# A change to a kernel

A Trainium2 kernel in raw Bass. Each change is traced through the code before it is run; then its result is given, and at the end why.

## The inputs

From the reference program:

~~~python
kernel_name = 'mk_lm_tower_d1_tok_ids512_r4_9efc51'
~~~

The reference program's inputs, by name, type and shape:

~~~text
x: int32 [32, 128]
itok_BS_0_21: int32 [32, 128]
L0_tok_W_embed: float32 [22, 128]
L0_tok_W_proj: float32 [128, 128]
L0_tok_b_proj: float32 [128]
L0_tok_W_gap: float32 [256]
L0_tok_b_gap: float32 [1]
L0_attn_Wq: float32 [8, 16]
L0_attn_Wk: float32 [8, 16]
L0_attn_Wv: float32 [8, 16, 16]
L0_attn_Wm: float32 [128, 128]
L0_ffn_Wg: float32 [128, 8]
L0_ffn_W: float32 [8, 128, 512]
L0_ffn_V: float32 [8, 128, 512]
L0_ffn_W2: float32 [8, 512, 128]
~~~

## The kernel

This version passes the check below. Parts that the changes do not touch are left out, as marked.

~~~python
import concourse.bass as bass
from concourse import mybir
from contextlib import ExitStack
def tower(nc, tok_x, tok_y, we_t, w_proj, b_proj, w_gap, b_gap, iota66, wqk_pl, wv_bd, w_m, w_g, w_up, v_up, w_down,
          eye, below, head_mask, row_consts, rank8, region0, out):
    f32 = mybir.dt.float32
    i32 = mybir.dt.int32
    ALU = mybir.AluOpType
    ACT = mybir.ActivationFunctionType
    AX = mybir.AxisListType
    NB, T, E = 32, 128, 128
    NV = we_t.shape[1]
    H = T // 2
# ... lines 14 to 21 stand in the diff
    ctx = ExitStack()
    with ctx:
        def sb(name, shape, dt=f32):
            return ctx.enter_context(nc.sbuf_tensor(name, shape, dt))
        def pb(name, shape, dt=f32):
            return ctx.enter_context(nc.psum_tensor(name, shape, dt))
        def sem(name):
# ... lines 29 to 35 stand in the diff
        NH, HD = 8, 16
        NQ = NB // 4
        TILES = 2 * NB * T // 128 + NX
        ROW = E + 2
        EPS = 1e-5
        xd_dram = nc.dram_tensor("xd_dram", (NX * REG + 128, ROW), f32).ap()
        y_dram = nc.dram_tensor("y_dram", (2 * NB * T, E), f32).ap()
        fr, bf16 = mybir.dt.float32r, mybir.dt.bfloat16
        V3 = 3 * NV
        wet_sb = sb("wet_sb", [E, NV])
        wproj_sb = sb("wproj_sb", [E, E])
        bproj_sb = sb("bproj_sb", [E, 1])
# ... lines 48 to 55 stand in the diff
        wqk_hi = sb("wqk_hi", [E, 4, 128], fr)
        wqk_lo = sb("wqk_lo", [E, 4, 128], fr)
        wm_hi = sb("wm_hi", [E, E], fr)
        wm_lo = sb("wm_lo", [E, E], fr)
        wg_sb = sb("wg_sb", [E, NX])
        eye_sb = sb("eye_sb", [128, 128])
# ... lines 62 to 67 left out
        run = sb("run", [128, NB + 1, NX])
        tokf = sb("tokf", [128, 2, NB])
        padt = sb("padt", [128, ROW])
        tili = sb("tili", [128, 4, TILES + 8], i32)
        tl = sb("tl", [128, 4, NX])
        ps = pb("ps", [128, 8, 512])
# ... lines 74 to 113 stand in the diff
        wdn = sb("wdn", [128, NX, FC, 2, E], fr)
        def parts_of(c):
            kind, e = c // NX, c % NX
            staged = stage[c % 2][:]
            if kind == 2:
                return wdn[:, e, :, 0, :], wdn[:, e, :, 1, :], staged.rearrange("p (c n) -> p c n", n=E)
            hi, lo = ((wup_hi, wup_lo), (vup_hi, vup_lo))[kind]
            return hi[:, e, :], lo[:, e, :], staged
# ... lines 122 to 128 left out
        on = [sb(f"on{k}", [T, 4, T]) for k in range(2)]
# ... lines 130 to 155 left out
        first = sb("first", [128, 4])
# ... lines 157 to 160 left out
        slot = sb("slot", [128, NQ, 2, 4], i32)
# ... lines 162 to 172 left out
        dest = sb("dest", [128, 4], i32)
# ... lines 174 to 183 left out
        s_cnt = sem("s_cnt")
        s_small = sem("s_small")
        s_smallv = sem("s_smallv")
        s_gyp = sem("s_gyp")
        s_gy = sem("s_gy")
        s_thp = sem("s_thp")
# ... lines 190 to 198 stand in the diff
        s_diff = sem("s_diff")
        s_coef = sem("s_coef")
        s_lnrow = sem("s_lnrow")
# ... lines 202 to 210 stand in the diff
        s_tokx = sem("s_tokx")
        s_thw = [sem(f"s_thw{c}") for c in range(BLKS)]
        s_xntl = sem("s_xntl")
        s_ontl = sem("s_ontl")
# ... lines 215 to 283 left out
        block = ctx.enter_context(nc.Block())
        def need(eng, s, n):
            if n > 0:
                eng.wait_ge(s, n)
        def shifted(t, row, rows, second):
            a = t[:, row:row + rows, 0:H]
            return bass.AP(tensor=a.tensor, offset=a.offset, ap=[a.ap[0], [H + 1, rows], [1, second], [1, H]])
# ... lines 291 to 301 stand in the diff
                piece(n + ahead)
        def quad(piece, n, ahead):
            if (n + ahead) % 4 == 0 and 0 <= n + ahead < NB:
                piece((n + ahead) // 4)
        def pta(n):
            return n + (n + 1) // 2
        def ptd(n):
            return n // 2
        def at_tile(k):
            return slice(k, k + 1) if isinstance(k, int) else bass.ds(k, 1)
# ... lines 312 to 317 stand in the diff
            sp.dma_start(tokx[:], tok_x.partition_broadcast(V3)).then_inc(s_tokx, 16)
            sp.wait_ge(s_thf, NQ)
            sp.wait_ge(s_thr, NQ)
            for c in range(BLKS):
                lo, hi = c * ROWS, min((c + 1) * ROWS, T)
                sp.dma_start(th_dram[0][:, lo:hi, :].rearrange("b i j -> i b j"), thf[lo:hi, :, :]).then_inc(s_thw[c], 16)
                sp.dma_start(th_dram[1][:, T - hi:T - lo, :].rearrange("b i j -> i b j"),
                             thr[T - hi:T - lo, :, :]).then_inc(s_thw[c], 16)
                sp.wait_ge(s_thw[c], 32)
                sp.wait_ge(s_cnt, 2)
                for h in range(2):
# ... lines 329 to 349 stand in the diff
                need(sp, s_e2, q - 1)
                b = slice(4 * q, 4 * q + 4)
                sp.dma_start(h0q[q % 3][:], l_dram[0, b].rearrange("b i j -> i b j")).then_inc(s_ldq[q], 16)
                sp.dma_start(lbq[q % 2][:], l_dram[1, b].rearrange("b i j -> i b j")).then_inc(s_ldq[q], 16)
            def load_weights(c):
                kind, e = c // NX, c % NX
                need(sp, s_whi, c - 1)
                need(sp, s_wlo, c - 1)
# ... lines 358 to 369 left out
            for e in range(NX):
                row = sp.value_load(tili[0:1, 2, e:e + 1], min_val=0, max_val=NX * REG)
                sp.dma_start(xd_dram[bass.ds(row, 128), :], padt[:]).then_inc(s_padw, 16)
# ... lines 373 to 378 left out
            def load(k, c):
                row = sp.value_load(tili[0:1, 0, bass.ds(k, 1)] if not isinstance(k, int) else tili[0:1, 0, k:k + 1],
# ... lines 381 to 384 left out
                sp.dma_start(xrow[c], xd_dram[bass.ds(row, 128), :]).then_inc(s_xr[c], 16)
# ... lines 386 to 392 left out
            for q in range(NQ):
                b = slice(4 * q, 4 * q + 4)
# ... lines 395 to 397 left out
            for q in range(NQ):
                b = slice(4 * q, 4 * q + 4)
# ... lines 400 to 403 left out
        def _(pe):
            def three(dst, a, b, first=True, last=True):
                nc.tensor.matmul(dst, a[0], b[0], start=first, stop=False)
                nc.tensor.matmul(dst, a[0], b[1], start=False, stop=False)
                return nc.tensor.matmul(dst, a[1], b[0], start=False, stop=last)
            pe.wait_ge(s_in, 16 * 6)
            nc.tensor.matmul(ps[:, 0, 0:NV], wproj_sb[:], wet_sb[:], start=True, stop=True).then_inc(s_small, 1)
            pe.wait_ge(s_smallv, 1)
            nc.tensor.matmul(ps[0:NV, 1, 0:NV], zt[:], zt[:], start=True, stop=True)
            nc.tensor.matmul(ps[0:NV, 2, 0:2], zt[:], wgap_sb[:], start=True, stop=True).then_inc(s_small, 1)
            pe.wait_ge(s_smallv, 2)
            pe.wait_ge(s_ohy, 1)
            for q in range(NQ):
                nc.tensor.matmul(ps[0:V3, q, :], gpart[:, :, :].rearrange("p k v -> p (k v)"), ohy[:, 512 * q:512 * q + 512],
                                 start=True, stop=True).then_inc(s_gyp, 1)
            pe.wait_ge(s_oh, 1)
            for q in range(NQ):
                pe.wait_ge(s_gy, q + 1)
                for k in range(4):
                    b = 4 * q + k
                    m = nc.tensor.matmul(ps[:, q, T * k:T * k + T], ohx[:, b * T:b * T + T], gy[:, b * T:b * T + T],
                                         start=True, stop=True)
                m.then_inc(s_thp, 1)
            pe.wait_ge(s_cnt, 3)
            pe.wait_ge(s_thf, 1)
            pe.wait_ge(s_thr, 1)
            pe.wait_ge(s_const, 16 * 10)
            pe.wait_ge(s_thf, 2)
            pe.wait_ge(s_thr, 2)
            nc.tensor.matmul(ps[:, 1, 0:E], raw_v[:], raw_m[:], start=True, stop=True)
# ... lines 434 to 439 stand in the diff
                for k in range(4):
                    m = nc.tensor.transpose(ps[:, 0, T * k:T * k + T], xn[q % 2][:, k, :], eye_sb[:])
                m.then_inc(s_xntp, 1)
            def project(q):
# ... lines 444 to 446 left out
                need(pe, s_msk, q - 4)
                for k in range(4):
                    c = slice(T * k, T * k + T)
# ... lines 450 to 452 left out
            def distances(n):
                q, k = n // 4, n % 4
                g = slice(32 * k, 32 * k + 32)
                pe.wait_ge(s_qk, q + 1)
                need(pe, s_sq, n)
                need(pe, s_mn, n)
# ... lines 459 to 462 left out
            def turn_and_attend(n):
                turned = n - 1
                q, k = turned // 4, turned % 4
                if n < NB:
                    pe.wait_ge(s_p, n + 1)
                    need(pe, s_pta, pta(n))
                    need(pe, s_ptd, ptd(n))
                if n > 0:
                    need(pe, s_pta, pta(n))
                    need(pe, s_ptd, ptd(n))
                    pe.wait_ge(s_va, q + 1)
                    need(pe, s_on, turned)
                for h in range(NH):
                    if n < NB:
                        last = nc.tensor.transpose(ps[:, 5 + h // 4, T * (h % 4):T * (h % 4) + T],
                                                   sq[n % 3][:, T * h:T * h + T], eye_sb[:])
                        if h == NH - 1:
                            last.then_inc(s_ptp, 1)
# ... lines 481 to 486 left out
            def turn_heads(q):
# ... lines 488 to 490 left out
                need(pe, s_x3t, q - 1)
                for k in range(4):
                    m = nc.tensor.transpose(ps[:, 0, T * k:T * k + T], on[q % 2][:, k, :], eye_sb[:])
# ... lines 494 to 539 left out
            def column(k, c):
# ... lines 541 to 544 left out
                nc.tensor.transpose(ps[:, 0, 0:T], xrow[c][:, 0:E], eye_sb[:]).then_inc(s_xcp, 1)
# ... lines 546 to 554 left out
            def turn(k, c):
# ... lines 556 to 559 left out
                for n in range(FC):
                    m = nc.tensor.transpose(ps[:, 5 + 2 * (c % 2), T * n:T * n + T], hid[c % 2][:, T * n:T * n + T],
                                            eye_sb[:])
                m.then_inc(s_htp, 1)
            def down(k, c, e):
# ... lines 565 to 568 left out
                for n in range(FC):
                    b = slice(T * n, T * n + T)
                    low = [hidt_lo[c % 2][:, b], wdn[:, bass.ds(e, 1), n, 0, :].rearrange("p e n -> p (e n)")]
                    both = wdn[:, bass.ds(e, 1), n, :, :].rearrange("p e j n -> p (e j n)")
# ... lines 573 to 585 left out
            def pe_tiles(first, count):
                places = range(count)
                expert = {0: expert_of(first)}
                for n in places:
                    k, c = first + n, n % 4
# ... lines 591 to 608 left out
        def _(act):
            for dst, src in ((wet_sb[:], we_t), (wproj_sb[:], w_proj), (bproj_sb[:], b_proj),
                             (wgap_sb[:], w_gap), (bgap_sb[:], b_gap), (iota_sb[:], iota66)):
                act.dma_start(dst, src).then_inc(s_in, 16)
            for dst, src in ((raw_qk[:], wqk_pl.rearrange("g e c -> e g c")), (raw_v[:], wv_bd), (raw_m[:], w_m),
# ... lines 614 to 619 stand in the diff
            for q in range(8):
                act.wait_ge(s_thp, q + 1)
                nc.scalar.activation(thf[:, 4 * q:4 * q + 4, :],
                                     ps[:, q, :].rearrange("p (b j) -> p b j", j=T), ACT.Copy).then_inc(s_thf, 1)
            act.wait_ge(s_const, 16 * 10)
            nc.scalar.activation(wqk_hi[:], raw_qk[:], ACT.Copy)
            nc.scalar.activation(below_sb[:], raw_below[:], ACT.Copy)
# ... lines 627 to 663 stand in the diff
                act.wait_ge(s_lnv, k)
                nc.scalar.activation(r1[:, c, 0:n, :], lnv[:, c, 0:n, :], ACT.Exp, scale=-0.5).then_inc(s_root, 1)
            rounds = [0]
            def posterior(q):
                act.wait_ge(s_e2, q + 1)
                nc.scalar.activation(h0q[q % 3][:], h0q[q % 3][:], ACT.Exp).then_inc(s_h0, 1)
# ... lines 670 to 675 left out
            def tokens_high(q):
                act.wait_ge(s_xntp, q + 1)
                need(act, s_qkp, q - 1)
                nc.scalar.activation(xnt_hi[q % 2][:], ps[:, 0, :], ACT.Copy).then_inc(s_xnt, 1)
            def values(q):
                need(act, s_o, 4 * q - 4)
                act.wait_ge(s_xn, q + 1)
                nc.scalar.activation(va[q % 2][:, :, :, 0:HD], xn[q % 2][:].rearrange("p b (h d) -> p b h d", d=HD),
                                     ACT.Copy).then_inc(s_va, 1)
            def qk_high(q):
                act.wait_ge(s_qkp, q + 1)
                need(act, s_qk, q)
                nc.scalar.activation(qk_hi[:], ps[:, 2, 0:T], ACT.Copy).then_inc(s_qkh, 1)
            def square(n):
                act.wait_ge(s_mn, n + 1)
                need(act, s_ptp, n - 2)
                nc.scalar.activation(sq[n % 3][:], ps[:, 3:5, :].rearrange("p a n -> p (a n)"),
                                     ACT.Square).then_inc(s_sq, 1)
            def exponentials(n):
                act.wait_ge(s_sub, n + 1)
                nc.scalar.activation(sq[n % 3][:], sq[n % 3][:], ACT.Exp, scale=-1.0 / HD ** 0.5).then_inc(s_p, 1)
            def turned(n):
                act.wait_ge(s_ptp, n + 1)
                need(act, s_o, n - 1)
                nc.scalar.activation(pt[n % 2][:, 0:512], ps[:, 5, :], ACT.Copy).then_inc(s_pta, 1)
                if n % 2 == 0:
                    nc.scalar.activation(pt[n % 2][:, 512:1024], ps[:, 6, :], ACT.Copy).then_inc(s_pta, 1)
            def heads_high(q):
                act.wait_ge(s_ontp, q + 1)
                need(act, s_rp, q)
                nc.scalar.activation(ont_hi[:], ps[:, 0, :], ACT.Copy).then_inc(s_ont, 1)
            def copy_inputs(q):
                act.wait_ge(s_x3, q + 1)
                need(act, s_sent, q - 1)
                nc.scalar.activation(pay[q % 2][:, :, 1, 0:E], pay[q % 2][:, :, 0, 0:E], ACT.Copy).then_inc(s_x3c, 1)
            def inputs(q):
                act.wait_ge(s_x3tp, q + 1)
                need(act, s_lgp, q)
                nc.scalar.activation(x3t[:], ps[:, 0, :], ACT.Copy).then_inc(s_x3t, 1)
            def gates(q):
                act.wait_ge(s_df, q + 1)
                nc.scalar.activation(gate[:, 1, :], gate[:, 0, :], ACT.Exp).then_inc(s_ex, 1)
            def weights_high(c):
                hi, _, staged = parts_of(c)
                act.wait_ge(s_stage[c % 2], 16 * (c // 2 + 1))
                nc.scalar.activation(hi, staged, ACT.Copy).then_inc(s_whi, 1)
# ... lines 722 to 737 left out
            def columns(k, c):
# ... lines 739 to 741 left out
                nc.scalar.activation(xcol_hi[c % 2], ps[:, 0, 0:T], ACT.Copy).then_inc(s_xc, 1)
# ... lines 743 to 747 left out
            def hidden_high(k, c):
# ... lines 749 to 751 left out
                nc.scalar.activation(hidt_hi[c % 2][:], ps[:, 5 + 2 * (c % 2), :], ACT.Copy).then_inc(s_ht, 1)
            def gated_low(k, c):
# ... lines 754 to 757 left out
                nc.scalar.activation(ylow[c % 2], ps[:, 6, E:2 * E], ACT.Copy,
                                     scale=rowgate[:, c:c + 1]).then_inc(s_ylow, 1)
# ... lines 760 to 777 left out
        def _(pool):
            pool.memset(padt[:], 0.0).then_inc(s_pad0, 1)
            pool.wait_ge(s_pad0, 1)
            pool.memset(padt[:, E:E + 1], float(2 * NB * T)).then_inc(s_pad0, 1)
            pool.iota(tili[:, 3, 0:TILES], [[1, TILES]], base=0, channel_multiplier=0)
# ... lines 783 to 815 stand in the diff
                m = mn[:, n % 3, :]
                v = sq[n % 3][:].rearrange("p (h s) -> p h s", s=T)
                pool.wait_ge(s_sq, n + 1)
                pool.tensor_tensor(v, v, bass.AP(tensor=m.tensor, offset=m.offset, ap=[m.ap[0], [1, NH], [0, T]]),
                                   ALU.subtract).then_inc(s_sub, 1)
            def send(q, pairs):
# ... lines 822 to 824 left out
                for k in pairs:
                    for j in range(2):
                        pool.indirect_dma_start(xd_dram, bass.IndirectOffsetOnAxis(slot[:, q, j, k:k + 1], 0),
# ... lines 828 to 832 left out
            def sent(q):
# ... lines 834 to 837 left out
                pool.engine_nop().then_inc(s_sent, 1)
# ... lines 839 to 843 left out
            def scatter(k, c):
# ... lines 845 to 847 left out
                pool.indirect_dma_start(y_dram, bass.IndirectOffsetOnAxis(dest[:, c:c + 1], 0), yrow[c], None,
                                        bounds_check=2 * NB * T - 1, oob_is_err=False).then_inc(s_ys[c], 16)
# ... lines 850 to 853 left out
        def _(dve):
            chain = [0]
            def link(ins):
                chain[0] += 1
                ins.then_inc(s_dv, 1)
                dve.wait_ge(s_dv, chain[0])
            V_ = nc.vector
            dve.wait_ge(s_small, 1)
            V_.tensor_scalar(zt[:], ps[:, 0, 0:NV], bproj_sb[:, 0:1], None, ALU.add).then_inc(s_smallv, 1)
            dve.wait_ge(s_in, 16 * 6)
            dve.wait_ge(s_tok, 16)
            V_.tensor_scalar(ohy[:], toky[:], iota_sb[0:NV, 0:1], None, ALU.is_equal).then_inc(s_ohy, 1)
            dve.wait_ge(s_small, 2)
            V_.tensor_copy(uv[:], ps[0:NV, 2, 0:2])
            link(V_.tensor_copy(gm[:], ps[0:NV, 1, 0:NV]))
            link(V_.tensor_copy(gpart[:, 0, :], gm[:]))
            link(V_.tensor_tensor(gleft[:, 0, :], gm[:], gpart[:, 0, :], ALU.subtract))
            link(V_.tensor_copy(gpart[:, 1, :], gleft[:, 0, :]))
            link(V_.tensor_tensor(gleft[:, 1, :], gleft[:, 0, :], gpart[:, 1, :], ALU.subtract))
# ... lines 873 to 876 left out
            V_.reduce_sum(cnt[:, 1, 0, :], ohy[:, :].rearrange("p (b i) -> p b i", i=T), AX.X).then_inc(s_cnt, 1)
            for q in range(8):
                dve.wait_ge(s_thf, q + 1)
                V_.tensor_copy(thr[:, 4 * q:4 * q + 4, :],
                               ps[:, q, :].rearrange("p (b j) -> p b j", j=T)[:, :, ::-1]).then_inc(s_thr, 1)
            dve.wait_ge(s_oh, 1)
            V_.reduce_sum(cnt[:, 0, 0, :], ohx[0:NV, :].rearrange("p (b i) -> p b i", i=T), AX.X).then_inc(s_cnt, 1)
            dve.wait_ge(s_cnt, 2)
# ... lines 885 to 892 stand in the diff
            dve.wait_ge(s_consts, 2)
# ... lines 894 to 988 stand in the diff
                dve.wait_ge(s_ldq[q], 32)
                link(V_.tensor_tensor(h[:], h[:], thf[:, b, :], ALU.subtract))
                for k in range(4):
                    m = V_.scalar_tensor_tensor(h[:, k, :], h[:, k, :], nvt[:, 4 * q + k:4 * q + k + 1],
                                                lbq[q % 2][:, k, ::-1], ALU.add, ALU.add)
                m.then_inc(s_e2, 1)
            def moments(c, src):
# ... lines 996 to 1001 left out
                m = V_.tensor_scalar(var[:, c, 0, :], mv[:, c, :, 1], EPS, None, ALU.add)
                if c == 0:
                    link(m)
                    m = V_.scalar_tensor_tensor(var[:, 0, 1, :], var[:, 0, 0, :], EPS, mv[:, 0, :, 1], ALU.mult, ALU.add)
                m.then_inc(s_var, 1)
            rounds = [0]
            def inverse_roots(c, n):
# ... lines 1009 to 1011 left out
                link(V_.tensor_tensor(t, r, r, ALU.mult))
                link(V_.tensor_tensor(t, t, y, ALU.mult))
                link(V_.tensor_scalar(t, t, -0.5, 1.5, ALU.mult, ALU.add))
                link(V_.tensor_tensor(r, r, t, ALU.mult))
# ... lines 1016 to 1018 left out
            def first_norms(q):
                h = h0q[q % 3]
                inverse_roots(0, 2)
                for k in range(4):
                    m = V_.tensor_scalar(x1[q % 2][:, k, :], h[:, k, :], mv[:, 0, k, 0:1], r1[:, 0, 0, k:k + 1],
                                         ALU.subtract, ALU.mult)
                link(m)
                need(dve, s_va, q - 1)
                need(dve, s_xntp, q - 1)
                for k in range(4):
                    m = V_.tensor_scalar(xn[q % 2][:, k, :], h[:, k, :], mv[:, 0, k, 0:1], r1[:, 0, 1, k:k + 1],
                                         ALU.subtract, ALU.mult)
                m.then_inc(s_xn, 1)
                V_.tensor_tensor(h1[:, 4 * q:4 * q + 4, :], h[:], x1[q % 2][:], ALU.add).then_inc(s_hx, 1)
            def tokens_low(q):
                dve.wait_ge(s_xnt, q + 1)
                need(dve, s_qkp, q - 1)
                V_.tensor_tensor(xnt_lo[q % 2][:], ps[:, 0, :], xnt_hi[q % 2][:].bitcast(f32),
                                 ALU.subtract).then_inc(s_xntl, 1)
            def queries_keys(q):
                dve.wait_ge(s_qkh, q + 1)
                need(dve, s_d, 4 * q - 4)
# ... lines 1041 to 1044 left out
                V_.tensor_tensor(kx[q % 2][:].rearrange("p (h s) -> p h s", s=T), each(qk_k[:], NH),
                                 over(mask_sb[:], T), ALU.mult).then_inc(s_qk, 1)
            def nearest(n):
# ... lines 1048 to 1051 left out
                V_.tensor_tensor(mn[:, n % 3, :], rc[:, 0, :], rc[:, 0, :], ALU.mult).then_inc(s_mn, 1)
# ... lines 1053 to 1057 left out
            def normalise(n):
# ... lines 1059 to 1063 left out
                V_.tensor_tensor(on[q % 2][:, k, :].rearrange("p (h d) -> p h d", d=HD), o[:, :, 0:HD],
                                 over(rc[:, 1, :], HD), ALU.mult).then_inc(s_on, 1)
            def heads_low(q):
                dve.wait_ge(s_ont, q + 1)
                need(dve, s_rp, q)
                V_.tensor_tensor(ont_lo[:], ps[:, 0, :], ont_hi[:].bitcast(f32), ALU.subtract).then_inc(s_ontl, 1)
            def residual(q):
                dve.wait_ge(s_rp, q + 1)
                b = slice(4 * q, 4 * q + 4)
                V_.tensor_tensor(h1[:, b, :], h1[:, b, :], ps[:, 1, :].rearrange("p (b j) -> p b j", j=T),
                                 ALU.add).then_inc(s_h1, 1)
# ... lines 1075 to 1089 left out
            def choose(q):
# ... lines 1091 to 1095 left out
                V_.tensor_tensor(msk[:], ohk[:, 0], ohk[:, 1], ALU.add).then_inc(s_msk, 1)
                V_.tensor_tensor(gate[:, 0, :], top[:, 1, :], top[:, 0, :], ALU.subtract).then_inc(s_df, 1)
# ... lines 1098 to 1119 left out
            def weights_low(c):
                hi, lo, staged = parts_of(c)
                dve.wait_ge(s_whi, c + 1)
                V_.tensor_tensor(lo, staged, hi.bitcast(f32), ALU.subtract).then_inc(s_wlo, 1)
# ... lines 1124 to 1142 left out
            V_.tensor_copy(tili[:, 2, 0:NX], run[:, NB, :]).then_inc(s_counts, 1)
# ... lines 1144 to 1158 left out
            def hidden(k, c):
# ... lines 1160 to 1163 left out
                V_.tensor_tensor(hid[c % 2], act_up[c % 2], ps[:, 3 + c % 2, :], ALU.mult).then_inc(s_hid, 1)
# ... lines 1165 to 1170 left out
            def column_low(k, c):
# ... lines 1172 to 1174 left out
                V_.tensor_tensor(xcol_lo[c % 2], ps[:, 0, 0:T], xcol_hi[c % 2].bitcast(f32),
                                 ALU.subtract).then_inc(s_xcl, 1)
            def hidden_low(k, c):
# ... lines 1178 to 1180 left out
                V_.tensor_tensor(hidt_lo[c % 2][:], ps[:, 5 + 2 * (c % 2), :], hidt_hi[c % 2][:].bitcast(f32),
                                 ALU.subtract).then_inc(s_htl, 1)
            def gated(k, c):
# ... lines 1184 to 1186 left out
                V_.scalar_tensor_tensor(yrow[c], ps[:, 6, 0:E], rowgate[:, c:c + 1], ylow[c % 2], ALU.mult,
                                        ALU.add).then_inc(s_y, 1)
# ... lines 1189 to 1207 left out
            for q in range(NQ):
                b = slice(4 * q, 4 * q + 4)
                dve.wait_ge(s_yl[q], 32)
                V_.tensor_tensor(h1[:, b, :], h1[:, b, :], ya[q], ALU.add).then_inc(s_fin, 1)
                dve.wait_ge(s_fin, 2 * q + 1)
                V_.tensor_tensor(h1[:, b, :], h1[:, b, :], yb[q], ALU.add).then_inc(s_fin, 1)
# ... lines 1214 to 1265 left out
~~~

## The check

Each version is built for the chip and then run in the instruction-level simulator with its race detector on. The run must end, and the outputs must be finite and agree with the reference within bounds. A version can fail by a data race, a semaphore race, a deadlock, NaN or inf, wrong values, a read of memory that it has not written, or a refusal by the build. The simulator fills memory that was never written with NaN and refuses most reads of bytes that still belong to an earlier tile.

## Change 1, to the kernel above

~~~diff
--- before.py
+++ after.py
@@ -14,8 +14,11 @@
     ROWS = 26
     BLKS = 5
     STEPS = ROWS * BLKS
-    GR = 1
-    NG = ROWS // GR
+    SKEW = 2
+    LAG = 2
+    PART = 4
+    PARTS = -(-ROWS // PART)
+    RT = STEPS + 3
     NEG = -100000000.0
     X0 = 2.0 ** -60
     LNX0 = 60.0 * 0.6931471805599453
@@ -29,7 +32,6 @@
             return ctx.enter_context(nc.semaphore(name))
         th_dram = nc.dram_tensor("th_dram", (2, NB, T, T), f32).ap()
         l_dram = nc.dram_tensor("l_dram", (2, NB, T, T), f32).ap()
-        v_dram = nc.dram_tensor("v_dram", (NB,), f32).ap()
         REG = NB * T + 128
         NX, F = 8, 512
         FC = F // 128
@@ -48,8 +50,7 @@
         wgap_sb = sb("wgap_sb", [E, 2])
         bgap_sb = sb("bgap_sb", [128, 1])
         iota_sb = sb("iota_sb", [V3, 1])
-        gap = sb("gap", [128, 1])
-        vtot = sb("vtot", [128, NB])
+        n2a = sb("n2a", [128, 1])
         nvt = sb("nvt", [128, NB])
         thf = sb("thf", [T, NB, T])
         h1 = thf
@@ -74,40 +75,40 @@
         align = ExitStack()
         def al(name, shape, dt=f32):
             return align.enter_context(nc.sbuf_tensor(name, shape, dt))
-        M = al("M", [128, STEPS + 2, H + 1])
-        X = al("X", [128, STEPS + 2, H + 1])
+        MX = al("MX", [128, 2, RT, H + 1])
+        M, X = MX[:, 0], MX[:, 1]
+        TH = al("TH", [128, STEPS, H + 1])
         C = al("C", [128, 2, H])
-        N = al("N", [128, ROWS, H])
-        first_use = ExitStack()
-        toky = first_use.enter_context(nc.sbuf_tensor("toky", [NV, NB * T], i32))
-        first_use.close()
-        C3 = al("C3", [128, ROWS, 3, H])
         U = al("U", [128, 2, 2, H])
         V = al("V", [128, 2, H])
-        LNX = al("LNX", [128, ROWS, H + 1])
         lrow = al("lrow", [128, H + 1])
+        ledge = al("ledge", [128, 1])
         x0row = al("x0row", [128, H + 1])
         raw_qk = al("raw_qk", [E, 4, 128])
         raw_v = al("raw_v", [E, E])
         raw_m = al("raw_m", [E, E])
         raw_below = al("raw_below", [128, 128])
+        ones_f = al("ones_f", [128, 128])
         tokid = al("tokid", [128, 2, NB], i32)
+        bgap2 = al("bgap2", [128, 1])
         zt = al("zt", [E, NV])
         gm = al("gm", [NV, NV])
         gpart = al("gpart", [NV, 3, NV], bf16)
         gleft = al("gleft", [NV, 2, NV])
         uv = al("uv", [NV, 2])
         cnt = al("cnt", [NV, 2, 4, NB])
+        zdiag = al("zdiag", [128, NB])
+        thr = al("thr", [T, NB, T])
+        gy = al("gy", [V3, NB * T], bf16)
         onehot = ExitStack()
+        toky = onehot.enter_context(nc.sbuf_tensor("toky", [NV, NB * T], i32))
         tokx = onehot.enter_context(nc.sbuf_tensor("tokx", [V3, NB * T], i32))
         ohx = onehot.enter_context(nc.sbuf_tensor("ohx", [V3, NB * T], bf16))
         ohy = onehot.enter_context(nc.sbuf_tensor("ohy", [NV, NB * T], bf16))
-        gy = onehot.enter_context(nc.sbuf_tensor("gy", [V3, NB * T], bf16))
-        onehot.enter_context(nc.sbuf_tensor("gap_to_thr", [128, 2 * STEPS * H - NB * T - 5 * NB * T // 2], f32))
-        thr = onehot.enter_context(nc.sbuf_tensor("thr", [T, NB, T], f32))
         onehot.close()
-        TH = al("TH", [128, STEPS, H])
-        TAS = al("TAS", [128, STEPS, H])
+        N = al("N", [128, ROWS, H])
+        C3 = al("C3", [128, ROWS, 3, H])
+        LNX = al("LNX", [128, 3 * ROWS, H])
         align.close()
         wup_hi, wup_lo, vup_hi, vup_lo = (
             sb(n, [128, NX, F], fr) for n in ("wup_hi", "wup_lo", "vup_hi", "vup_lo"))
@@ -190,9 +191,8 @@
         s_thf = sem("s_thf")
         s_thr = sem("s_thr")
         s_th = [sem(f"s_th{c}") for c in range(BLKS)]
-        s_pad = sem("s_pad")
         s_gap = sem("s_gap")
-        s_tas = sem("s_tas")
+        s_edge = sem("s_edge")
         s_init = sem("s_init")
         s_gauge = sem("s_gauge")
         s_lin = sem("s_lin")
@@ -202,9 +202,10 @@
         s_ren = sem("s_ren")
         s_lnx = sem("s_lnx")
         s_l = sem("s_l")
-        s_lst = sem("s_lst")
-        s_vst = sem("s_vst")
-        s_v = sem("s_v")
+        s_lst = [sem(f"s_lst{c}") for c in range(BLKS)]
+        s_lend = sem("s_lend")
+        s_zd = sem("s_zd")
+        s_zp = sem("s_zp")
         s_e2 = sem("s_e2")
         s_out = sem("s_out")
         s_ohy = sem("s_ohy")
@@ -291,11 +292,33 @@
         def cells(t, s, lo, hi):
             return t[:, s, lo:hi]
         def span(c, h):
-            lo, hi = max(c * ROWS, h), min((c + 1) * ROWS, T + h)
+            lo, hi = max(c * ROWS, SKEW * h), min((c + 1) * ROWS, T + SKEW * h)
             return lo, hi
         def lane_rows(t, d, h, lo, hi):
-            a = t[d, :, lo - h:hi - h, :] if d == 0 else t[d, :, T - (hi - h):T - (lo - h), :][:, ::-1, :]
+            lo, hi = lo - SKEW * h, hi - SKEW * h
+            a = t[d, :, lo:hi, :] if d == 0 else t[d, :, T - hi:T - lo, :][:, ::-1, :]
             return a[:, :, H * h:H * h + H]
+        def slot_of(s):
+            return s % (3 * ROWS)
+        def part_rows(i, c):
+            return i * ROWS + PART * c + 1, i * ROWS + min(PART * c + PART, ROWS) + 1
+        def edge_rows(i, k):
+            of_m = i * ROWS + k + 1 if k <= ROWS - 3 else None
+            of_x = i * ROWS + k - LAG + 1 if 0 <= k - LAG <= ROWS - 3 else None
+            return of_m, of_x
+        m_edge, x_edge, edges = {}, {}, 0
+        for i in range(BLKS):
+            for k in range(ROWS + LAG):
+                of_m, of_x = edge_rows(i, k)
+                if of_m or of_x:
+                    edges += 1
+                if of_m:
+                    m_edge[of_m + SKEW] = edges
+                if of_x:
+                    x_edge[of_x + SKEW] = edges
+            if i < BLKS - 1:
+                edges += 1
+                m_edge[i * ROWS + ROWS + SKEW] = edges
         STEPS_OF_ATTENTION = range(-18, NB + 19)
         def pair(piece, n, ahead):
             if 0 <= n + ahead < NB:
@@ -312,6 +335,7 @@
         def round_of(k, c):
             return 16 * (k // 4 + 1) if isinstance(k, int) else (k - c) * 4 + 16
         CHUNKS = 3 * NX
+        stored = [64] * (BLKS - 1) + [96]
         @block.sync
         def _(sp):
             sp.dma_start(toky[:], tok_y.partition_broadcast(NV)).then_inc(s_tok, 16)
@@ -329,21 +353,27 @@
                     lo, hi = span(c, h)
                     for d in range(2):
                         lane = 64 * h + 32 * d
-                        sp.dma_start(TH[lane:lane + 32, lo:hi, :],
+                        sp.dma_start(TH[lane:lane + 32, lo:hi, 1:H + 1],
                                      lane_rows(th_dram, d, h, lo, hi)).then_inc(s_th[c], 16)
-            for c in range(BLKS):
-                sp.wait_ge(s_l, c + 1)
+            def store_rows(c, first, end):
                 for h in range(2):
                     lo, hi = span(c, h)
+                    lo, hi = max(lo, c * ROWS + first), min(hi, c * ROWS + end)
+                    if lo >= hi:
+                        continue
                     for d in range(2):
                         lane = 64 * h + 32 * d
                         sp.dma_start(lane_rows(l_dram, d, h, lo, hi),
-                                     LNX[lane:lane + 32, lo - c * ROWS:hi - c * ROWS, 1:H + 1]).then_inc(s_lst, 16)
-            sp.dma_start(v_dram.rearrange("(b o) -> b o", o=1),
-                         LNX[64:96, T - (BLKS - 1) * ROWS, H:H + 1]).then_inc(s_vst, 16)
-            sp.wait_ge(s_vst, 16)
-            sp.dma_start(vtot[:, :], v_dram.partition_broadcast(128)).then_inc(s_v, 16)
-            sp.wait_ge(s_lst, 16 * 4 * BLKS)
+                                     LNX[lane:lane + 32, slot_of(lo):slot_of(lo) + hi - lo, :]).then_inc(s_lst[c], 16)
+            for c in range(BLKS - 1):
+                sp.wait_ge(s_l, PARTS * (c + 1))
+                store_rows(c, 0, ROWS)
+            sp.wait_ge(s_l, PARTS * BLKS - 1)
+            store_rows(BLKS - 1, 0, PART * (PARTS - 1))
+            sp.wait_ge(s_lend, 1)
+            store_rows(BLKS - 1, PART * (PARTS - 1), ROWS)
+            for c in range(BLKS):
+                sp.wait_ge(s_lst[c], stored[c])
             def load_quad(q):
                 need(sp, s_hx, q - 2)
                 need(sp, s_xn, q - 2)
@@ -434,6 +464,9 @@
             nc.tensor.matmul(ps[:, 0, 0:1], cnt[:, 0].rearrange("p r b -> p (r b)"), uv[:, 0:1], start=True, stop=False)
             nc.tensor.matmul(ps[:, 0, 0:1], cnt[:, 1].rearrange("p r b -> p (r b)"), uv[:, 1:2],
                              start=False, stop=True).then_inc(s_small, 1)
+            pe.wait_ge(s_zd, 1)
+            pe.wait_ge(s_gap, 1)
+            nc.tensor.matmul(ps[:, 0, 0:NB], ones_f[64:96, :], zdiag[64:96, :], start=True, stop=True).then_inc(s_zp, 1)
             def turn_tokens(q):
                 pe.wait_ge(s_xn, q + 1)
                 need(pe, s_x3t, q - 4)
@@ -614,6 +647,7 @@
                              (wg_sb[:], w_g), (eye_sb[:], eye), (raw_below[:], below), (mask_sb[:], head_mask),
                              (rowc_sb[:], row_consts), (rank8_sb[:], rank8), (region_sb[:], region0)):
                 act.dma_start(dst, src).then_inc(s_const, 16)
+            nc.scalar.preload_act_table_set("natural_log_exp_and_others")
             for q in range(8):
                 act.wait_ge(s_gyp, q + 1)
                 nc.scalar.activation(gy[:, 512 * q:512 * q + 512], ps[0:V3, q, :], ACT.Copy).then_inc(s_gy, 1)
@@ -627,37 +661,52 @@
             act.wait_ge(s_small, 3)
             nc.scalar.activation(wm_hi[:], ps[:, 1, 0:E], ACT.Copy).then_inc(s_wraw, 1)
             act.wait_ge(s_gap, 1)
-            act.wait_ge(s_pad, 1)
-            act.wait_ge(s_cnt, 2)
-            act.wait_ge(s_init, 1)
-            def left_scores(c):
-                act.wait_ge(s_th[c], 64)
-                if c == 2:
-                    for b in range(BLKS):
-                        act.wait_ge(s_thw[b], 32)
-                r = slice(c * ROWS, (c + 1) * ROWS)
-                nc.scalar.activation(TAS[:, r, 0:1], M[:, r, 0:1], ACT.Identity, bias=gap[:, 0:1],
-                                     scale=0.0).then_inc(s_tas, 1)
-                nc.scalar.activation(TAS[:, r, 1:H], TH[:, r, 0:H - 1], ACT.Identity,
-                                     bias=gap[:, 0:1]).then_inc(s_tas, 1)
-            left_scores(0)
-            left_scores(1)
+            act.wait_ge(s_init, 3)
+            def coefficients(s, k):
+                act.wait_ge(s_diff, 2 * s + 1)
+                nc.scalar.activation(C3[:, k, 0, :], C3[:, k, 0, :], ACT.Exp, bias=n2a[:, 0:1]).then_inc(s_coef, 1)
+                act.wait_ge(s_diff, 2 * s + 2)
+                nc.scalar.activation(C3[:, k, 1:3, :], C3[:, k, 1:3, :], ACT.Exp).then_inc(s_coef, 1)
+            def to_right_half(i, k):
+                of_m, of_x = edge_rows(i, k)
+                if of_m:
+                    act.wait_ge(s_gauge, 3 * of_m)
+                if of_x:
+                    act.wait_ge(s_lin, 3 * of_x)
+                if of_m and of_x:
+                    a, b = MX[0:64, 0, of_m, H:H + 1], MX[64:128, 0, of_m + SKEW, 0:1]
+                    apart = (RT - (of_m - of_x)) * (H + 1)
+                    nc.scalar.activation(bass.AP(tensor=b.tensor, offset=b.offset, ap=[b.ap[0], [apart, 2]]),
+                                         bass.AP(tensor=a.tensor, offset=a.offset, ap=[a.ap[0], [apart, 2]]),
+                                         ACT.Copy).then_inc(s_edge, 1)
+                elif of_m:
+                    nc.scalar.activation(M[64:128, of_m + SKEW, 0:1], M[0:64, of_m, H:H + 1], ACT.Copy).then_inc(s_edge, 1)
+                elif of_x:
+                    nc.scalar.activation(X[64:128, of_x + SKEW, 0:1], X[0:64, of_x, H:H + 1], ACT.Copy).then_inc(s_edge, 1)
+            def logs(i, c):
+                first, end = part_rows(i, c)
+                act.wait_ge(s_lin, 3 * (end - 1))
+                if i > 2:
+                    act.wait_ge(s_lst[i - 3], stored[i - 3])
+                at = slot_of(first - 1)
+                nc.scalar.activation(LNX[:, at:at + end - first, :], X[:, first:end, 1:H + 1], ACT.Ln).then_inc(s_lnx, 1)
             for i in range(BLKS):
-                for g in range(NG):
-                    r = slice(GR * g, GR * g + GR)
-                    act.wait_ge(s_diff, i * (2 * NG) + 2 * g + 1)
-                    nc.scalar.activation(C3[:, r, 0, :], C3[:, r, 0, :], ACT.Exp).then_inc(s_coef, 1)
-                    act.wait_ge(s_diff, i * (2 * NG) + 2 * g + 2)
-                    nc.scalar.activation(C3[:, r, 1:3, :], C3[:, r, 1:3, :], ACT.Exp,
-                                         bias=gap[:, 0:1]).then_inc(s_coef, 1)
-                act.wait_ge(s_lin, i * (4 * ROWS) + 4 * ROWS - 1)
-                nc.scalar.activation(lrow[:, :], cells(X, i * ROWS + ROWS, 0, H + 1), ACT.Ln).then_inc(s_lnrow, 1)
-                act.wait_ge(s_ren, i * 2 + 4)
-                need(act, s_lst, i * 64)
-                nc.scalar.activation(LNX[:, :, :], X[:, bass.ds(i * ROWS + 1, ROWS), :], ACT.Ln).then_inc(s_lnx, 1)
-                if i + 2 < BLKS:
-                    left_scores(i + 2)
-            nc.scalar.preload_act_table_set("natural_log_exp_and_others")
+                last = i * ROWS + ROWS
+                for k in range(ROWS + LAG):
+                    if k < ROWS:
+                        coefficients(i * ROWS + k, k)
+                    to_right_half(i, k)
+                    done = k - LAG + 1
+                    if done > 0 and done % PART == 0:
+                        logs(i, done // PART - 1)
+                if i < BLKS - 1:
+                    act.wait_ge(s_lin, 3 * last - 3)
+                    nc.scalar.activation(ledge[0:64, :], X[0:64, last - 1, H:H + 1], ACT.Ln).then_inc(s_lnrow, 1)
+                    act.wait_ge(s_lin, 3 * last)
+                    nc.scalar.activation(lrow[:, :], cells(X, last, 0, H + 1), ACT.Ln).then_inc(s_lnrow, 1)
+                    act.wait_ge(s_ren, 3 * i + 3)
+                    nc.scalar.activation(M[64:128, last + SKEW, 0:1], M[0:64, last, H:H + 1], ACT.Copy).then_inc(s_edge, 1)
+                logs(i, PARTS - 1)
             def root(k, c, n):
                 act.wait_ge(s_var, k)
                 nc.scalar.activation(lnv[:, c, 0:n, :], var[:, c, 0:n, :], ACT.Ln).then_inc(s_lnv, 1)
@@ -783,33 +832,45 @@
             pool.memset(ones_sb[:], 1.0).then_inc(s_consts, 1)
             pool.iota(tokid[:], [[NB * T, 2], [T, NB]], base=0, channel_multiplier=1).then_inc(s_consts, 1)
             pool.memset(M[:, :, 0:1], NEG)
-            pool.memset(M[:, 0, 1:H + 1], NEG)
             pool.memset(x0row[:], X0)
             pool.memset(X[:, :, 0:1], X0)
-            pool.memset(X[:, 0, 1:H + 1], X0).then_inc(s_init, 1)
+            pool.memset(X[:, 0, 1:H + 1], X0)
+            pool.memset(ones_f[:], 1.0)
+            pool.memset(TH[:, :, 0:1], 0.0).then_inc(s_init, 1)
             pool.wait_ge(s_init, 1)
-            pool.memset(M[0:64, 0, 0:1], 0.0).then_inc(s_init, 1)
-            pool.wait_ge(s_thp, 8)
-            pool.wait_ge(s_cnt, 2)
-            pool.memset(TH[64:128, 0, :], NEG)
-            pool.memset(TH[0:64, T:STEPS, :], 0.0)
-            pool.memset(TH[64:128, T + 1:STEPS, :], 0.0).then_inc(s_pad, 1)
+            pool.memset(M[0:64, 0, 1:H + 1], NEG)
+            pool.memset(M[0:64, 0, 0:1], 0.0)
+            pool.memset(TH[0:64, T:STEPS, 1:H + 1], 0.0).then_inc(s_init, 1)
+            pool.wait_ge(s_init, 2)
+            pool.memset(M[64:128, 0, 1:H + 1], 0.0)
+            pool.memset(TH[64:128, 0, 1:H + 1], 0.0)
+            pool.memset(TH[64:128, 1, 1:H + 1], NEG).then_inc(s_init, 1)
+            def add_gauge(i, c):
+                first, end = part_rows(i, c)
+                at = slot_of(first - 1)
+                pool.wait_ge(s_lnx, PARTS * i + c + 1)
+                pool.tensor_tensor(LNX[:, at:at + end - first, :], LNX[:, at:at + end - first, :],
+                                   M[:, first:end, 1:H + 1], ALU.add).then_inc(s_l, 1)
             for i in range(BLKS):
-                for g in range(NG):
-                    r = slice(GR * g, GR * g + GR)
-                    n = N[:, r, :]
-                    pool.wait_ge(s_gauge, i * (4 * ROWS) + (4 * GR * (g + 1) - 1))
-                    pool.tensor_tensor(C3[:, r, 0:2, :], shifted(M, i * ROWS + GR * g, GR, 2),
+                for k in range(ROWS):
+                    s = i * ROWS + k
+                    n = N[:, k, :]
+                    pool.wait_ge(s_gauge, 3 * s + 2)
+                    pool.tensor_tensor(C3[:, k, 0:2, :], shifted(M, s, 1, 2),
                                        bass.AP(tensor=n.tensor, offset=n.offset,
-                                               ap=[n.ap[0], [H, GR], [0, 2], [1, H]]),
+                                               ap=[n.ap[0], [H, 1], [0, 2], [1, H]]),
                                        ALU.subtract).then_inc(s_diff, 1)
-                    pool.tensor_tensor(C3[:, r, 2, :], M[:, bass.ds(i * ROWS + GR * g + 1, GR), 0:H], n,
-                                       ALU.subtract).then_inc(s_diff, 1)
-                if i < BLKS - 1:
-                    pool.wait_ge(s_lnx, i + 1)
-                    pool.tensor_tensor(LNX[:, :, :], LNX[:, :, :], M[:, i * ROWS + 1:i * ROWS + ROWS + 1, :],
-                                       ALU.add).then_inc(s_l, 1)
-            pool.wait_ge(s_lst, 16 * 4 * BLKS)
+                    pool.wait_ge(s_gauge, 3 * s + 3)
+                    pool.tensor_tensor(C3[:, k, 2, :], M[:, s + 1, 0:H], n, ALU.subtract).then_inc(s_diff, 1)
+                    if k == 1 and i > 0:
+                        add_gauge(i - 1, PARTS - 1)
+                    done = k - LAG
+                    if done > 0 and done % PART == 0:
+                        add_gauge(i, done // PART - 1)
+                for c in range((ROWS - 1 - LAG) // PART, PARTS - 1):
+                    add_gauge(i, c)
+            for c in range(BLKS):
+                pool.wait_ge(s_lst[c], stored[c])
             for r in range(2):
                 pool.memset(va[r][:, :, :, HD:HD + 1], 1.0).then_inc(s_consts, 1)
             def below_least(n):
@@ -885,8 +946,9 @@
             for k in range(1, 4):
                 m = V_.tensor_copy(cnt[:, :, k, :], cnt[:, :, 0, :])
             m.then_inc(s_cnt, 1)
+            link(V_.tensor_scalar(bgap2[:], bgap_sb[:], -2.0, None, ALU.mult))
             dve.wait_ge(s_small, 3)
-            V_.tensor_scalar(gap[:], ps[:, 0, 0:1], 1.0 / T, bgap_sb[:, 0:1], ALU.mult, ALU.add).then_inc(s_gap, 1)
+            V_.tensor_scalar(n2a[:], ps[:, 0, 0:1], -2.0 / T, bgap2[:, 0:1], ALU.mult, ALU.add).then_inc(s_gap, 1)
             dve.wait_ge(s_wraw, 1)
             V_.tensor_tensor(wqk_lo[:], raw_qk[:], wqk_hi[:].bitcast(f32), ALU.subtract)
             V_.tensor_tensor(wm_lo[:], ps[:, 1, 0:E], wm_hi[:].bitcast(f32), ALU.subtract)
@@ -894,95 +956,90 @@
             V_.tensor_copy(tokf[:], tokid[:])
             V_.tensor_copy(run[:, 0, :], region_sb[:]).then_inc(s_consts, 1)
             dve.wait_ge(s_gap, 1)
-            dve.wait_ge(s_init, 2)
+            dve.wait_ge(s_init, 3)
             dve.wait_ge(s_consts, 3)
-            dve.engine_nop().then_inc(s_ren, 1)
-            dve.engine_nop().then_inc(s_ren, 1)
             def row(t, s):
                 return cells(t, s, 1, H + 1)
             for i in range(BLKS):
                 def gauge(k):
                     s = i * ROWS + k
-                    done = i * (4 * ROWS) + 4 * k
                     c = C[:, k % 2, :]
                     def best_from_above():
-                        if k == 0:
-                            dve.wait_ge(s_ren, i * 2 + 2)
-                            dve.wait_ge(s_tas, 2 * i + 2)
-                        else:
-                            dve.wait_ge(s_gauge, done - 1)
-                        nc.vector.scalar_tensor_tensor(c, row(M, s), gap[:, 0:1], cells(M, s, 0, H),
+                        if k == 0 and i > 0:
+                            dve.wait_ge(s_ren, 3 * i)
+                        need(dve, s_gauge, 3 * s)
+                        nc.vector.scalar_tensor_tensor(c, cells(M, s, 0, H), n2a[:, 0:1], row(M, s),
                                                        ALU.add, ALU.max).then_inc(s_gauge, 1)
                     def best_of_row():
-                        dve.wait_ge(s_gauge, done + 1)
-                        nc.vector.tensor_tensor_scan(N[:, k, :], cells(TAS, s, 0, H), c,
+                        if k == 0:
+                            dve.wait_ge(s_th[i], 64)
+                        dve.wait_ge(s_gauge, 3 * s + 1)
+                        if s + 1 in m_edge:
+                            dve.wait_ge(s_edge, m_edge[s + 1])
+                        nc.vector.tensor_tensor_scan(N[:, k, :], cells(TH, s, 0, H), c,
                                                      cells(M, s + 1, 0, 1), ALU.add,
                                                      ALU.max).then_inc(s_gauge, 1)
                     def add_theta():
-                        dve.wait_ge(s_gauge, done + 2)
-                        nc.vector.tensor_tensor(row(M, s + 1), N[:, k, :], cells(TH, s, 0, H),
+                        dve.wait_ge(s_gauge, 3 * s + 2)
+                        nc.vector.tensor_tensor(row(M, s + 1), N[:, k, :], cells(TH, s, 1, H + 1),
                                                 ALU.add).then_inc(s_gauge, 1)
-                    def to_right_half():
-                        if k < ROWS - 1:
-                            dve.wait_ge(s_gauge, done + 3)
-                            nc.vector.tensor_copy(M[64:128, bass.ds(s + 2, 1), 0:1],
-                                                  M[0:64, bass.ds(s + 1, 1), H:H + 1]).then_inc(s_gauge, 1)
-                    return [best_from_above, best_of_row, add_theta, to_right_half]
+                    return [best_from_above, best_of_row, add_theta]
                 def linear(k):
                     s = i * ROWS + k
-                    done = i * (4 * ROWS) + 4 * k
                     def weigh():
-                        if k % GR == 0:
-                            dve.wait_ge(s_coef, i * (2 * NG) + 2 * (k // GR) + 2)
-                        if k == 0:
-                            dve.wait_ge(s_ren, i * 2 + 2)
-                        else:
-                            dve.wait_ge(s_lin, done - 1)
+                        dve.wait_ge(s_coef, 2 * s + 2)
+                        if k == 0 and i > 0:
+                            dve.wait_ge(s_ren, 3 * i)
+                        need(dve, s_lin, 3 * s)
                         x = shifted(X, s, 1, 2)
                         x = bass.AP(tensor=x.tensor, offset=x.offset, ap=[x.ap[0], x.ap[2], x.ap[3]])
                         nc.vector.tensor_tensor(U[:, k % 2], x, C3[:, k, 0:2, :], ALU.mult).then_inc(s_lin, 1)
                     def add():
-                        dve.wait_ge(s_lin, done + 1)
+                        dve.wait_ge(s_lin, 3 * s + 1)
                         nc.vector.tensor_tensor(V[:, k % 2, :], U[:, k % 2, 0, :], U[:, k % 2, 1, :],
                                                 ALU.add).then_inc(s_lin, 1)
                     def scan():
-                        dve.wait_ge(s_lin, done + 2)
+                        dve.wait_ge(s_lin, 3 * s + 2)
+                        if s + 1 in x_edge:
+                            dve.wait_ge(s_edge, x_edge[s + 1])
                         nc.vector.tensor_tensor_scan(row(X, s + 1), C3[:, k, 2, :], V[:, k % 2, :],
                                                      cells(X, s + 1, 0, 1), ALU.mult,
                                                      ALU.add).then_inc(s_lin, 1)
-                    def to_right_half():
-                        if k < ROWS - 1:
-                            dve.wait_ge(s_lin, done + 3)
-                            nc.vector.tensor_copy(X[64:128, bass.ds(s + 2, 1), 0:1],
-                                                  X[0:64, bass.ds(s + 1, 1), H:H + 1]).then_inc(s_lin, 1)
-                    return [weigh, add, scan, to_right_half]
-                LAG = 3
+                    return [weigh, add, scan]
                 for k in range(ROWS + LAG):
                     a = gauge(k) if k < ROWS else []
                     b = linear(k - LAG) if k >= LAG else []
-                    for n in range(4):
+                    for n in range(3):
                         if a:
                             a[n]()
                         if b:
                             b[n]()
                 last = i * ROWS + ROWS
-                dve.wait_ge(s_lnrow, i + 1)
-                nc.vector.scalar_tensor_tensor(cells(M, last, 0, H + 1), lrow[:, :], LNX0,
-                                               cells(M, last, 0, H + 1), ALU.add, ALU.add).then_inc(s_gauge, 1)
-                nc.vector.tensor_copy(cells(X, last, 0, H + 1), x0row[:]).then_inc(s_lin, 1)
-                dve.wait_ge(s_gauge, i * (4 * ROWS) + 4 * ROWS)
-                dve.wait_ge(s_lin, i * (4 * ROWS) + 4 * ROWS)
-                nxt = last + 1
-                nc.vector.tensor_copy(M[64:128, bass.ds(nxt, 1), 0:1], M[0:64, bass.ds(last, 1), H:H + 1]).then_inc(s_ren, 1)
-                nc.vector.tensor_copy(X[64:128, bass.ds(nxt, 1), 0:1], X[0:64, bass.ds(last, 1), H:H + 1]).then_inc(s_ren, 1)
-            dve.wait_ge(s_lnx, BLKS)
-            V_.tensor_tensor(LNX[:, :, :], LNX[:, :, :], M[:, STEPS - ROWS + 1:STEPS + 1, :], ALU.add).then_inc(s_l, 1)
+                if i < BLKS - 1:
+                    dve.wait_ge(s_lnrow, 2 * i + 1)
+                    nc.vector.scalar_tensor_tensor(M[64:128, last + 1, 0:1], ledge[0:64, :], LNX0,
+                                                   M[0:64, last - 1, H:H + 1], ALU.add, ALU.add).then_inc(s_ren, 1)
+                    dve.wait_ge(s_lnrow, 2 * i + 2)
+                    nc.vector.scalar_tensor_tensor(cells(M, last, 0, H + 1), lrow[:, :], LNX0,
+                                                   cells(M, last, 0, H + 1), ALU.add, ALU.add).then_inc(s_ren, 1)
+                    nc.vector.tensor_copy(cells(X, last, 0, H + 1), x0row[:]).then_inc(s_ren, 1)
+            lo, hi = part_rows(BLKS - 1, PARTS - 1)
+            at = slot_of(lo - 1)
+            dve.wait_ge(s_lnx, PARTS * BLKS)
+            V_.tensor_tensor(LNX[:, at:at + hi - lo, :], LNX[:, at:at + hi - lo, :],
+                             M[:, lo:hi, 1:H + 1], ALU.add).then_inc(s_lend, 1)
+            dve.wait_ge(s_lend, 1)
+            z = slot_of(T - 1 + SKEW)
+            total = LNX[64:96, z, H - 1:H]
+            V_.scalar_tensor_tensor(zdiag[64:96, :],
+                                    bass.AP(tensor=total.tensor, offset=total.offset, ap=[total.ap[0], [0, NB]]),
+                                    n2a[64:96, 0:1], eye_sb[64:96, 64:96], ALU.add, ALU.mult).then_inc(s_zd, 1)
             def over(a, n):
                 return bass.AP(tensor=a.tensor, offset=a.offset, ap=[a.ap[0], a.ap[1], [0, n]])
             def each(a, n):
                 return bass.AP(tensor=a.tensor, offset=a.offset, ap=[a.ap[0], [0, n], a.ap[1]])
-            dve.wait_ge(s_v, 16)
-            link(V_.tensor_scalar(nvt[:], vtot[:], -1.0, LNX0, ALU.mult, ALU.add))
+            dve.wait_ge(s_zp, 1)
+            link(V_.tensor_scalar(nvt[:], ps[:, 0, 0:NB], -1.0, LNX0, ALU.mult, ALU.add))
             def log_posterior(q):
                 b = slice(4 * q, 4 * q + 4)
                 h = h0q[q % 3]
~~~

### Trace

1. Diff, in order.
 - Constants: `SKEW=2`, `LAG=2`, `PART=4`, `PARTS=7`, `RT=133`. `v_dram`, `gap` and `vtot` go; `n2a` comes.
 - SBUF: `MX` holds M and X; `TH` gets 65 columns. `ledge`, `ones_f`, `bgap2` and `zdiag` are new. N, C3 and LNX (78 slots) overlay `toky/tokx/ohx/ohy`.
 - Semaphores: `s_edge`, `s_lst[5]`, `s_lend`, `s_zd` and `s_zp` come. `s_pad`, `s_tas`, `s_vst` and `s_v` go.
 - SP: TH loads shift by one column; stores go by block.
 - PE: a matmul into bank 0 from `zdiag`.
 - ACT: exps, edge copies and logs. Pool: initial rows, differences and gauge adds.
 - DVE: three ops per step, a new renormalisation, `zdiag`, and `nvt` from PSUM.

2. Space.
 - MX 69160 + TH 33800 + C/U/V 2048 + lrow/ledge/x0row 524 + raw tensors and `ones_f` 4096 + tokid 256 + bgap2 4 = 109888. With NV = 22 (from `iota66`): 492 for zt to uv, cnt 1024, zdiag 128, thr 16384, gy 8192 = 136108.
 - Onehot is 49152 against N+C3+LNX at 46592, so the peak is 185260. The printed persistent tensors come to about 26040, making 211300 of about 212800.
 - Lines 62 to 67 are left out; `below_sb` and `ones_sb` probably take 256 each. The total cannot be closed; a small refusal risk remains.

3. Do N, C3 and LNX overwrite live one-hots? DVE's first N write follows `wait_ge(s_gap, 1)` and `s_small` 3. PE raised that after all `ohx/ohy` matmuls and after `s_cnt` 3, which covers the reductions. Pool follows `s_gauge`, ACT follows `s_lin`. This closes.

4. Boundary rows.
 - Right row 0 is 0 with cell 0 at NEG, and TH step 0 is 0, so row 1 is 0. TH step 1 has columns 1.. at NEG, so row 2 is about NEG, the lattice boundary. Right row 3 takes its cell 0 from left row 1.
 - X on rows 1 and 2 stays finite and positive (prefix sums of X0). At step 2 its weight is exp(NEG) = 0, so no NaN.
 - `span(0,1)` is 2..26 and `span(4,1)` is 104..130. Left TH rows 128 and 129 are zeroed. Every block has four loads, so `s_th[i]` reaches 64.

5. Do edge counts match ACT's increments?
 - Block 0: k=0,1 copy M only (counts 1, 2); k=2..23 copy both; k=24,25 copy X only, count 26. The end copy makes 27, `m_edge[28]`.
 - The table and the code use the same conditions. The paired copy steps `(133-2)*65` = 8515 elements, landing at X row of_x on the source and of_x+2 on the destination. Rows stay below 133.

6. Deadlock?
 - Middle trip s=10: `best_of_row` needs M row 11, copied from row 9 at ACT k=8. ACT waits `s_gauge` 27 and `s_lin` 21, both issued earlier by DVE. Its log at k=9 waits `s_lin` 24, linear step 7, issued in DVE iteration 9; that step's X edge came from ACT k=7.
 - Pool at k=10 adds part 1, logged at ACT k=9. The last loop add is c=4, c=5 follows the loop, and c=6 comes at the next block's k=1. For the last block DVE adds it, so `s_l` ends at 34 = `PARTS*BLKS-1`. No cycle.

7. Renormalisation.
 - DVE's `s_ren` reaches 3 per block; the end copy waits for `3*i+3`. M[last] gains ln X + LNX0 and X[last] becomes X0, so the later `logs(i, 6)` plus M gives the same sum.
 - Row last+1 on the right takes row last-1 plus `ledge`, with X cell X0. Both inputs start at partition 0.
 - Ring reuse of N and C3: DVE waited on `s_lnrow`, hence on `s_lin` 3*last, hence on all diffs and coefficients. This closes.

8. LNX slots and stores. Block 3 reuses block 0's slots after `s_lst[0]` 64. Block 4 stores four DMAs, then only the right pair for 128..130, since the left has lo = hi. That is 96, matching `stored`. Slot 129 % 78 = 51, column 63, lanes 64..95 hold Z.

9. Formula. With scores gauged by -gap(i+j), forward plus backward owes gap(2T+2) and Z owes 2T gap, leaving 2 gap = -n2a. `nvt = -(Z'+n2a)+LNX0` agrees. The `zdiag` diagonal against ones in partitions 64..95 broadcasts each batch. `eye_sb` was waited for by ACT before `s_wraw`, which DVE waits on.

10. Bank 0: the new matmul waits on `s_gap` for DVE's earlier read. The next write there follows `s_xn`, after DVE's `nvt` read. The Trainium skill's PSUM page makes any two engines in one bank and quadrant a collision; these are ordered. fp32 output in one bank is legal.

11. Who may reuse `zdiag`, `ones_f` and LNX after `align.close()`?
 - SP proceeds to `load_quad` after `s_lst` only, and Pool to `va` memsets likewise. Neither waits for `s_zd` or `s_zp`. DVE reads LNX slot 51 and PE reads `ones_f`/`zdiag` in that window.
 - Summed by sizes alone, relative offsets are about 109116..109628 for `ones_f`, about 111404..111532 for `zdiag` and about 175788 for slot 51. Later tensors: four weights 65536, `wdn` to 98304, then unseen sizes. Whether h0q, lbq, stage or `va` cover those bytes stands in left-out lines 122 to 155. The race is possible but not shown.

12. ACT's and DVE's own later writes: `posterior` follows `s_e2`, which DVE raises after `s_zp`. DVE waits on `s_zp` itself. These are ordered.

13. Weighing. The recurrence, counts, rings and formula trace clean. The riskiest new access is PE's read of `ones_f`/`zdiag` beside SP's first loads; only the unseen placement closes it. Space is the second risk. With no certain fault, a pass is forecast, and a data race is the leading alternative.

Verdict before the run: it passes the check (chance of passing: 60 in 100).

### Result

The version passed the check.

## Why change 1 passed

A near version failed with a semaphore race:

~~~text
SemaphoreRace: Activation (I-4041) waits for semaphore $127 s_lst >= 64, which can be met by SP (I-97) (incremented it to 16), SP (I-98) (incremented it to 32), SP (I-99) (incremented it to 48), SP (I-100) (incremented it to 64) and also by SP (I-107) (incremented it to 144), SP (I-108) (incremented it to 160), SP (I-109) (incremented it to 176), SP (I-110) (incremented it to 192): on hardware the wait may pass after either.
~~~

From that version to this one (the hunks that bear on the fault; 4 others are left out):

~~~diff
--- before.py
+++ after.py
@@ -204,5 +203,5 @@
         s_lnx = sem("s_lnx")
         s_l = sem("s_l")
-        s_lst = sem("s_lst")
+        s_lst = [sem(f"s_lst{c}") for c in range(BLKS)]
         s_lend = sem("s_lend")
         s_zd = sem("s_zd")
@@ -337,5 +336,5 @@
             return 16 * (k // 4 + 1) if isinstance(k, int) else (k - c) * 4 + 16
         CHUNKS = 3 * NX
-        STORED = 16 * (4 * BLKS + 2)
+        stored = [64] * (BLKS - 1) + [96]
         @block.sync
         def _(sp):
@@ -366,5 +365,5 @@
                         lane = 64 * h + 32 * d
                         sp.dma_start(lane_rows(l_dram, d, h, lo, hi),
-                                     LNX[lane:lane + 32, slot_of(lo):slot_of(lo) + hi - lo, :]).then_inc(s_lst, 16)
+                                     LNX[lane:lane + 32, slot_of(lo):slot_of(lo) + hi - lo, :]).then_inc(s_lst[c], 16)
             for c in range(BLKS - 1):
                 sp.wait_ge(s_l, PARTS * (c + 1))
@@ -374,5 +373,6 @@
             sp.wait_ge(s_lend, 1)
             store_rows(BLKS - 1, PART * (PARTS - 1), ROWS)
-            sp.wait_ge(s_lst, STORED)
+            for c in range(BLKS):
+                sp.wait_ge(s_lst[c], stored[c])
             def load_quad(q):
                 need(sp, s_hx, q - 2)
@@ -687,5 +687,6 @@
                 first, end = part_rows(i, c)
                 act.wait_ge(s_lin, 3 * (end - 1))
-                need(act, s_lst, 64 * (i - 2))
+                if i > 2:
+                    act.wait_ge(s_lst[i - 3], stored[i - 3])
                 at = slot_of(first - 1)
                 nc.scalar.activation(LNX[:, at:at + end - first, :], X[:, first:end, 1:H + 1], ACT.Ln).then_inc(s_lnx, 1)
@@ -869,5 +870,6 @@
                 for c in range((ROWS - 1 - LAG) // PART, PARTS - 1):
                     add_gauge(i, c)
-            pool.wait_ge(s_lst, STORED)
+            for c in range(BLKS):
+                pool.wait_ge(s_lst[c], stored[c])
             for r in range(2):
                 pool.memset(va[r][:, :, :, HD:HD + 1], 1.0).then_inc(s_consts, 1)
~~~

The fragile place is the three-block ring in `LNX`. `slot_of` gives block 3 the slots of block 0, so ACT's `logs(3, c)` must know that block 0's four stores have landed.

In the near version every store incremented one `s_lst`, and ACT used `need(act, s_lst, 64 * (i - 2))`, which is 64 at block 3. The message says 64 can be met by I-97 to I-100 (16 to 64) and also by I-107 to I-110 (144 to 192), the third group of four. That group can be in flight: SP issues block 2's stores once `s_l` reaches 21, which Pool raises at `k == 1` of block 3, while ACT first logs block 3 at `k` = 5. The Trainium skill's DMA page gives the same rule: DMAs in flight that share a semaphore can fill each other's count, so 64 need not mean that block 0 landed.

Here `then_inc(s_lst[c], 16)` with `act.wait_ge(s_lst[i - 3], stored[i - 3])` leaves only block 0's 4 × 16 = 64. Block 4 stores four DMAs and then two; SP and Pool wait only for the full 96.

The old kernel also shared `s_lst`, but ACT waited for `i * 64`, all stores so far, before refilling its single-block `LNX`, so no later store could be in flight.

The trace in hindsight. The forecast was right. Step 8 came closest: it checked the ring wait, 64 for block 0, and the count of 96 for block 4, but never asked which other stores could raise the awaited semaphore, the very thing that broke the near version. Step 4's row 1 value rests on the untested sign of `n2a`; row 2 is about NEG either way. Step 2's space sum and step 11's overlay doubt rested on left-out lines. The pass settles that the kernel fits and that the checker found no race on `ones_f`, `zdiag` or slot 51; it settles nothing about the chip.

To carry over. When a buffer written out by DMA grows from one block to a ring, check each wait that frees a slot: if it needs less than the total of all stores that can be issued by then, the stores that it does not count must not share its semaphore, unless they are ordered after the ones that it counts.
